# Moving the remainder of two query pieces of the second batch from VectorE to ScalarE and GpSimd

A Trainium2 kernel in raw Bass, reviewed for correctness before it was run.

## The reference

~~~python
import numpy as np
import jax
import jax.numpy as jnp
def _softmax(x, axis=-1):
    return jax.nn.softmax(x, axis=axis)
def _gelu(x):
    return jax.nn.gelu(x, approximate=True)
def _silu(x):
    return jax.nn.silu(x)
def _sigmoid(x):
    return jax.nn.sigmoid(x)
def _layernorm(x, axis=-1, eps=1e-05):
    m = jnp.mean(x, axis=axis, keepdims=True)
    v = jnp.var(x, axis=axis, keepdims=True)
    return (x - m) / jnp.sqrt(v + eps)
def _scatter_add(tgt, idx, src, axis=0):
    return tgt.at[idx].add(src)
def _segment_sum(src, seg, n):
    return jax.ops.segment_sum(src, seg, n)
kernel_name = 'mk_sandwich_d1_jaxref_r4_fad10a'
def setup_inputs(seed: int=0):
    np.random.seed(seed)
    _w = jnp.asarray
    def _L0_attn_setup():
        import jax, jax.numpy as jnp
        import numpy as np
        N_EMBD = 256
        N_HEAD = 16
        HEAD_DIM = N_EMBD // N_HEAD
        LATENT_DIM = N_EMBD // 2
        B, T = (4, 512)
        key = jax.random.key(seed)
        ks = jax.random.split(key, 5)
        def init(k, fan_in, fan_out):
            bound = 1.0 / np.sqrt(fan_in)
            return jax.random.uniform(k, (fan_in, fan_out), jnp.float32, -bound, bound)
        return {'x': jax.random.normal(ks[0], (B, T, N_EMBD), jnp.float32), 'Wc_down': init(ks[1], N_EMBD, LATENT_DIM), 'Wq_up': init(ks[2], LATENT_DIM, N_EMBD), 'Wkv_up': init(ks[3], LATENT_DIM, 2 * HEAD_DIM), 'Wc_proj': init(ks[4], N_EMBD, N_EMBD)}
    _L0_attn_in = _L0_attn_setup()
    def _L0_ffn_setup():
        import jax, jax.numpy as jnp
        import numpy as np
        E = 8
        D = 256
        F = 1024
        S, B = (512, 2)
        LN_EPS = 1e-05
        def _moe_forward(input_features, centroids, ln_g, ln_b, W1, b1, W2, b2):
            s, b, d = input_features.shape
            x = jnp.swapaxes(input_features, 0, 1).reshape(-1, d)
            logits = x.astype(jnp.float32) @ centroids.astype(jnp.float32).T
            assign = jnp.argmax(logits, axis=-1)
            onehot = jax.nn.one_hot(assign, E, dtype=x.dtype)
            disp = jnp.einsum('te,td->etd', onehot, x)
            mu = disp.mean(-1, keepdims=True)
            var = disp.var(-1, keepdims=True)
            xn = (disp - mu) * jax.lax.rsqrt(var + LN_EPS)
            xn = xn * ln_g[:, None, :] + ln_b[:, None, :]
            h = jax.nn.relu(jnp.einsum('etd,edf->etf', xn, W1) + b1[:, None, :])
            y = jnp.einsum('etf,efd->etd', h, W2) + b2[:, None, :]
            y = disp + y
            out = jnp.einsum('te,etd->td', onehot, y)
            return jnp.swapaxes(out.reshape(b, s, d), 0, 1)
        key = jax.random.key(seed)
        ks = jax.random.split(key, 8)
        scale_in = 1.0 / np.sqrt(D)
        scale_ff = 1.0 / np.sqrt(F)
        return {'input_features': jax.random.normal(ks[0], (S, B, D), dtype=jnp.float32), 'centroids': jax.random.normal(ks[1], (E, D), dtype=jnp.float32) * scale_in, 'ln_g': jnp.ones((E, D), dtype=jnp.float32), 'ln_b': jnp.zeros((E, D), dtype=jnp.float32), 'W1': jax.random.normal(ks[2], (E, D, F), dtype=jnp.float32) * scale_in, 'b1': jax.random.normal(ks[3], (E, F), dtype=jnp.float32) * 0.01, 'W2': jax.random.normal(ks[4], (E, F, D), dtype=jnp.float32) * scale_ff, 'b2': jax.random.normal(ks[5], (E, D), dtype=jnp.float32) * 0.01}
    _L0_ffn_in = _L0_ffn_setup()
    _d = {'L0_attn_x': _L0_attn_in['x'], 'L0_attn_Wc_down': _L0_attn_in['Wc_down'], 'L0_attn_Wq_up': _L0_attn_in['Wq_up'], 'L0_attn_Wkv_up': _L0_attn_in['Wkv_up'], 'L0_attn_Wc_proj': _L0_attn_in['Wc_proj'], 'L0_ffn_centroids': _L0_ffn_in['centroids'], 'L0_ffn_ln_g': _L0_ffn_in['ln_g'], 'L0_ffn_ln_b': _L0_ffn_in['ln_b'], 'L0_ffn_W1': _L0_ffn_in['W1'], 'L0_ffn_b1': _L0_ffn_in['b1'], 'L0_ffn_W2': _L0_ffn_in['W2'], 'L0_ffn_b2': _L0_ffn_in['b2']}
    _x0 = _d['L0_attn_x']
    _d['L0_attn_x'] = jax.random.normal(jax.random.fold_in(jax.random.key(seed), 1), (4, 1024, 256), dtype=_x0.dtype)
    del _x0
    return _d
def reference(L0_attn_x, L0_attn_Wc_down, L0_attn_Wq_up, L0_attn_Wkv_up, L0_attn_Wc_proj, L0_ffn_centroids, L0_ffn_ln_g, L0_ffn_ln_b, L0_ffn_W1, L0_ffn_b1, L0_ffn_W2, L0_ffn_b2):
    def _L0_attn_ref(x, Wc_down, Wq_up, Wkv_up, Wc_proj):
        import jax, jax.numpy as jnp
        import numpy as np
        N_EMBD = 256
        N_HEAD = 16
        HEAD_DIM = N_EMBD // N_HEAD
        LATENT_DIM = N_EMBD // 2
        B, T = (4, 512)
        Bsz, Tlen, C = x.shape
        latent = x @ Wc_down
        q = (latent @ Wq_up).reshape(Bsz, Tlen, N_HEAD, HEAD_DIM)
        kv = latent @ Wkv_up
        k, v = (kv[..., :HEAD_DIM], kv[..., HEAD_DIM:])
        scale = 1.0 / np.sqrt(HEAD_DIM)
        att = jnp.einsum('bthd,bsd->bhts', q, k) * scale
        causal = jnp.tril(jnp.ones((Tlen, Tlen), dtype=bool))
        att = jnp.where(causal[None, None], att, -jnp.inf)
        att = jax.nn.softmax(att, axis=-1)
        y = jnp.einsum('bhts,bsd->bthd', att, v).reshape(Bsz, Tlen, C)
        return y @ Wc_proj
    def _L0_ffn_ref(input_features, centroids, ln_g, ln_b, W1, b1, W2, b2):
        import jax, jax.numpy as jnp
        import numpy as np
        E = 8
        D = 256
        F = 1024
        S, B = (512, 2)
        LN_EPS = 1e-05
        def _moe_forward(input_features, centroids, ln_g, ln_b, W1, b1, W2, b2):
            s, b, d = input_features.shape
            x = jnp.swapaxes(input_features, 0, 1).reshape(-1, d)
            logits = x.astype(jnp.float32) @ centroids.astype(jnp.float32).T
            assign = jnp.argmax(logits, axis=-1)
            onehot = jax.nn.one_hot(assign, E, dtype=x.dtype)
            disp = jnp.einsum('te,td->etd', onehot, x)
            mu = disp.mean(-1, keepdims=True)
            var = disp.var(-1, keepdims=True)
            xn = (disp - mu) * jax.lax.rsqrt(var + LN_EPS)
            xn = xn * ln_g[:, None, :] + ln_b[:, None, :]
            h = jax.nn.relu(jnp.einsum('etd,edf->etf', xn, W1) + b1[:, None, :])
            y = jnp.einsum('etf,efd->etd', h, W2) + b2[:, None, :]
            y = disp + y
            out = jnp.einsum('te,etd->td', onehot, y)
            return jnp.swapaxes(out.reshape(b, s, d), 0, 1)
        return _moe_forward(input_features, centroids, ln_g, ln_b, W1, b1, W2, b2)
    x = L0_attn_x
    x = x + _layernorm(_L0_attn_ref(_layernorm(x, axis=-1), L0_attn_Wc_down, L0_attn_Wq_up, L0_attn_Wkv_up, L0_attn_Wc_proj), axis=-1)
    x = x + _layernorm(_L0_ffn_ref(_layernorm(x, axis=-1), L0_ffn_centroids, L0_ffn_ln_g, L0_ffn_ln_b, L0_ffn_W1, L0_ffn_b1, L0_ffn_W2, L0_ffn_b2), axis=-1)
    return x
_drawn_inputs = setup_inputs
def setup_inputs(seed=0):
    import zlib
    import numpy as np
    out = dict(_drawn_inputs(seed))
    spreads = {'L0_ffn_ln_g': (1.0, 0.2), 'L0_ffn_ln_b': (0.0, 0.311)}
    factors = {'L0_ffn_b1': 22.597, 'L0_ffn_b2': 8.0}
    for name, (base, spread) in spreads.items():
        noise = np.random.default_rng([zlib.crc32(name.encode()), seed]).standard_normal(out[name].shape)
        drawn = base * np.exp(spread * noise) if base else spread * noise
        out[name] = jnp.asarray(drawn.astype(out[name].dtype))
    for name, factor in factors.items():
        out[name] = (out[name] * factor).astype(out[name].dtype)
    return out
~~~

## The kernel before

This version passed the check below.

Parts that the change does not touch are left out, as marked.

~~~python
from contextlib import ExitStack
import concourse.bass as bass
import concourse.mybir as mybir
F32 = mybir.dt.float32
BF16 = mybir.dt.bfloat16
I32 = mybir.dt.int32
U32 = mybir.dt.uint32
ALU = mybir.AluOpType
ACT = mybir.ActivationFunctionType
AX = mybir.AxisListType.X
ds = bass.ds
P = 128
B, T, D = 4, 1024, 256
NTOK = B * T
NT = NTOK // P
TB = T // P
NH, HD = 16, 16
LAT = D // 2
GH = 4
NG = NH // GH
NQ = 512
QC = T // NQ
DC = D // P
EPS = 1e-5
SCALE = 1.0 / HD ** 0.5
LOWEST = -3.0e38
E, F = 8, 1024
FC = F // P
NPAR = 2 * DC + FC
NS = NT + E - 1
QPART = (0, 0, 0, 1, 1, 2)
KPART = (0, 1, 2, 0, 1, 0)
NR = len(QPART) * HD
KR = NR + 3
NB = B * NG
LATE = E - 2
QT = 4
RX = 4
OBT = 8
STEPS = [(c, j, max(0, j - c * (NQ // P)) * P) for c in range(QC) for j in range((c + 1) * (NQ // P))]
DIAG = [s for s, (c, j, off) in enumerate(STEPS) if j >= c * (NQ // P)]
LAST = len(STEPS) - 1
C0 = NQ // P - 1
PER = [max(1, NQ // (NQ - off) // 2 * 2) if NQ - off <= NQ // 2 else 1 for _, _, off in STEPS]
UNITS = [[tuple(range(h, h + per)) for h in range(0, GH, per)] for per in PER]
UNIT_AT = [sum(len(u) for u in UNITS[:s]) for s in range(len(STEPS) + 1)]
NU = UNIT_AT[-1]
RB = 4
RING = 4
STB = 3
SUMS = {0: (10,), 1: (11,), 3: (0,), 4: (1, 2), 5: (3,), 7: (4,), 8: (5,), 9: (6,), 10: (7,), 11: (8, 9)}
# ... lines 52 to 54 left out
BW = NQ // P
MS = GH * BW
# ... lines 57 to 66 left out
SETS = [max_units(c) for c in range(QC)]
MAXES = SETS[0] + SETS[1]
NM = len(MAXES)
SET_FIRST = [0, len(SETS[0])]
SET_LAST = [len(SETS[0]) - 1, NM - 1]
M_STEPS = 4
FIRST = ("k", "q00", "q01", "q10", "q11")
PIECES = {"q00": (0, 2), "q01": (0, 6), "k": (1, 3), "q10": (2, 2), "q11": (2, 6)}
ORDER = list(PIECES)
VALUES_AT = (1, 8)
KEPT = 2 * QC * HD
KEYS_AT = (1, 9)
def piece_no(b, name):
    return (b - 1) * len(ORDER) + ORDER.index(name)
def rows_of(name):
    return 2 * QC * HD if name == "k" else P
LEAD = 38
EARLY = 20
MIDDLE = 45
MLAT = 5
FIRST_MLAT = (4, 5)
# ... lines 88 to 114 left out
EVENTS, EVENT_AT = schedule()
TURN_AT = 3
CAST_BY_SCALAR = [EVENTS.index(("piece", 1, name)) for name in ("q00", "q01")]
LATE_AT = 4
PARTS_AT = 7
DONE = []
# ... lines 121 to 125 left out
DONE_AT = [DONE.index(event) + 1 for event in range(len(EVENTS))]
# ... lines 127 to 135 left out
def build(nc, x, Wc_down, Wq_up, Wkv_up, Wc_proj, centroids, ln_g, ln_b, W1, b1, W2, b2, out):
    nc.disable_value_cache = True
    with ExitStack() as ctx:
        sb = lambda name, shape, dt=F32: ctx.enter_context(nc.sbuf_tensor(name, shape, dt))
        sem = lambda name: ctx.enter_context(nc.semaphore(name))
        x1_rows = nc.dram_tensor("x1_rows", (NTOK, D), F32, kind="Internal").ap()
# ... lines 142 to 145 left out
        IDX = sb("IDX", [P, NS], I32)
        EX = sb("EX", [P, NS], I32)
# ... lines 148 to 152 left out
        Y = sb("Y", [P, NT * D])
        LT = sb("LT", [P, NTOK])
        LX = sb("LX", [P, NT, E])
# ... lines 156 to 159 left out
        PT = sb("PT", [P, NPAR, E])
# ... lines 161 to 163 left out
        G = thirds[0:E, 0:NPAR * P]
# ... lines 165 to 182 left out
def attention(nc, eps, eps2, spare, xv, Wc_down, Wq_up, Wkv_up, Wc_proj, centroids, ident, identb, Y, W1s, w1_v, w1_in,
              W2s, w2_v, w2_in, LT, LX, Wpx, xr_in, x1_rows, causal, thirds, lg, G, params, masks, IDX, EX, PT):
    below, ones, ints, intp = masks
    with ExitStack() as ctx:
        sb = lambda name, shape, dt=F32: ctx.enter_context(nc.sbuf_tensor(name, shape, dt))
        sem = lambda name: ctx.enter_context(nc.semaphore(name))
        psum = lambda name, shape, dt=F32: ctx.enter_context(nc.psum_tensor(name, shape, dt))
# ... lines 190 to 192 left out
        Q = W2s[:, 0:4, :].rearrange("p e f -> p (e f)").bitcast(BF16)\
            .rearrange("p (g c h q) -> p g c h q", g=NG, c=QC, h=GH)
        room_kv = sb("room_kv", [P, 4 * NQ])
        K = [room_kv[:, k * T // 2:(k + 1) * T // 2].bitcast(BF16) for k in range(2)]
        V = [room_kv[:, T + k * 2 * TB * HD:T + (k + 1) * 2 * TB * HD].rearrange("p (j d u) -> p j d u", j=TB, u=2)
# ... lines 198 to 202 left out
        MP = [sb(f"MP{k}", [P, QC + 1, MS]) for k in range(2)]
        mx = sb("mx", [P, MS])
        mr = sb("mr", [P, 2, MS])
        NMX = [sb(f"NMX{c}", [P, 3, MS], BF16) for c in range(QC)]
        MT = [sb(f"MT{c}", [3 * MS, P], BF16) for c in range(QC)]
# ... lines 208 to 215 left out
        q_in = [sem(f"q_in{g}") for g in range(NG)]
        def parts(name):
            if name == "k":
                return [t[:, :] for t in (K1, K2, K3)]
            c = int(name[-1])
            return [t[:, int(name[1]), c * NQ:(c + 1) * NQ] for t in (T1, T2, T3)]
        def weights(name):
            half = 2 * int(name[1])
            return WqT[:, half:half + 2, :, :].rearrange("p g d h -> p (g d h)")
        def piece(pe, b, name, bank):
            if name == "k":
                for c in range(QC):
# ... lines 228 to 247 left out
        W = QT * D
        X = Y
        XN = [W1s[:, 0, (2 + k) * F:(3 + k) * F].rearrange("p (i d) -> p i d", i=QT) for k in range(2)]
        XT = [W1s[:, c, e * F:(e + 1) * F].rearrange("p (c t) -> p c t", c=DC) for c, e in ((1, 2), (1, 3), (0, 5), (0, 1), (1, 1))]
        Wd = W1s[:, 0, 4 * F:4 * F + DC * LAT].rearrange("p (c n) -> p c n", c=DC)
        LC = W1s[:, 0, 4 * F + D:4 * F + D + NQ]
        Cn = W1s[0:E, 0, 4 * F + D + NQ:5 * F]
        SD = sb("SD", [P, NT])
        CT = sb("CT", [P, DC, 2 * HD])
# ... lines 257 to 293 left out
        HT = QT - 1
# ... lines 295 to 302 left out
        def norm_sync(sp):
# ... lines 304 to 311 left out
            def made(name, part):
                sp.wait_ge((first1, first2, first3)[part], FIRST.index(name) + 1)
            sp.wait_ge(ones_set, 6)
            for part in range(3):
# ... lines 316 to 319 left out
        def norm_gpsimd(pool):
# ... lines 321 to 335 left out
            def third(name):
                i, _, rest = spot(name)
                pool.wait_ge(first2, i + 1)
                pool.tensor_tensor(parts(name)[2], rest, parts(name)[1], ALU.subtract).then_inc(first3, 1)
            def part(t):
                pool.wait_ge(rstd, t + 1)
# ... lines 342 to 371 left out
        def norm_vector(dve):
# ... lines 373 to 396 left out
            def remainder(name):
                i, bank, rest = spot(name)
                dve.wait_ge(first1, i + 1)
                dve.tensor_tensor(rest, bank, parts(name)[0], ALU.subtract).then_inc(first_left, 1)
                if name == "k":
                    dve.tensor_copy(R1[KEPT:2 * KEPT, :], bank).then_inc(v_copied, 1)
            def norm(t):
                dve.wait_ge(rstd, t + 1)
# ... lines 405 to 420 left out
            remainder("k")
            remainder("q00")
            statistics(4, 1)
            remainder("q01")
            inverse(4, 1)
            norm(4)
# ... lines 427 to 461 left out
        def norm_tensor(pe):
# ... lines 463 to 466 left out
            def turn(t):
                past(pe, xt_copied, t - 1)
                for i in range(QT):
                    if i < HT:
                        pe.wait_ge(xn_dve, HT * t + i + 1)
                    else:
                        pe.wait_ge(xn_pool, (QT - HT) * t + i - HT + 1)
                    for c in range(DC):
# ... lines 475 to 477 left out
            def first(name):
# ... lines 479 to 481 left out
                past(pe, first_left, i - 1)
                if i == FIRST.index("k") + 2:
                    pe.wait_ge(v_copied, 1)
                piece(pe, 0, name, bank).then_inc(first_ready, 1)
            def c_turn():
                pe.wait_ge(c_step, 3)
# ... lines 488 to 495 left out
            first("k")
            first("q00")
            c_turn()
            down(pe, 2)
            turn(3)
            first("q01")
            down(pe, 3)
            x_parts(pe, 0)
# ... lines 504 to 514 left out
        def norm_scalar(act):
# ... lines 516 to 520 left out
            def x_copy(b):
                act.wait_ge(lx_ready, b + 1)
                act.activation(LC, lxp[b], ACT.Copy).then_inc(lx_copied, 1)
            def latent(t, k):
                act.wait_ge(lt_ready, t + 1)
                act.activation(LT[:, t * (QT * P):(t + 1) * (QT * P)], ltp[t], ACT.Copy).then_inc(lt_copied, 1)
            def second(name):
                i, _, rest = spot(name)
                act.wait_ge(first_left, i + 1)
                act.activation(parts(name)[1], rest, ACT.Copy).then_inc(first2, 1)
            def turned(t):
                act.wait_ge(xt_ready, t + 1)
                act.activation(XT[t % 5][:, :, :], xtp[t % 2][:, :, :], ACT.Copy).then_inc(xt_copied, 1)
            def c_copy():
                act.wait_ge(folds, 1)
                act.wait_ge(c_turned, 1)
                act.activation(CT[:, :, 0:E], lxp[0][:, 0:DC * E].rearrange("p (c e) -> p c e", c=DC),
                               ACT.Copy).then_inc(c_copied, 1)
            def first(name):
                i, bank, _ = spot(name)
                act.wait_ge(first_ready, i + 1)
                act.activation(parts(name)[0], bank, ACT.Copy).then_inc(first1, 1)
            root(0, 0)
            root(1, 1)
# ... lines 545 to 551 left out
            first("k")
            first("q00")
            second("k")
            latent(2, 0)
            second("q00")
            c_copy()
            turned(3)
            root(4, 1)
            first("q01")
            second("q01")
            latent(3, 1)
            x_copy(0)
# ... lines 564 to 571 left out
            first("q11")
            x_copy(1)
            second("q11")
            latent(5, 1)
            turned(6)
            turned(7)
            latent(6, 0)
            x_copy(2)
            return latent, x_copy
        PR = [W2s[:, 4 + k, :].rearrange("p (h q) -> p h q", h=GH) for k in range(RB - 1)]
        late = [W1s[:, c, LATE * F:E * F].rearrange("p (h q) -> p h q", h=GH) for c in range(DC)]
        PR.append(late[0])
        OS, DEN = [late[1][:, c, :] for c in range(QC)], [late[1][:, QC + c, :] for c in range(QC)]
        RC = [sb(f"RC{c}", [P, 2 * GH * NQ // P]) for c in range(QC)]
        den_rows = nc.dram_tensor("den_rows", (QC, 2 * GH, NQ), F32, kind="Internal").ap()
        YT = Y[:, :].rearrange("p (c t) -> p c t", c=DC)
        ST = [bank[:, k, :] for k in range(STB)]
        OB = bank[:, STB, :]
        ring = [bank[:, k, :] for k in (6, 7, 5, 4)]
        ring_ready = sem("ring_ready")
        ring_done = sem("ring_done")
        part1 = sem("part1")
        part2 = sem("part2")
        part3 = sem("part3")
        m_in = [[sem(f"m_in{g}_{c}") for c in range(QC)] for g in range(NG)]
        merged = sem("merged")
        m_step = sem("m_step")
        nmx_ready = sem("nmx_ready")
        st_ready = sem("st_ready")
        exp_done = sem("exp_done")
        masked = sem("masked")
        pv_done = sem("pv_done")
        o_copied = sem("o_copied")
        o_out = [sem(f"o_out{c}") for c in range(QC)]
        inverted = sem("den_inverted")
        den_out = [sem(f"den_out{c}") for c in range(QC)]
        den_in = [sem(f"den_in{c}") for c in range(QC)]
        normed = sem("normed")
        wp_in = sem("wp_in")
        wp_step = sem("wp_step")
        wp_turned = sem("wp_turned")
        NQD = NT // QT
        rows = [rows_in(LT, k) for k in range(RX)]
        YC = Y[:, :].rearrange("p (c t) -> p c t", c=DC)
        square = [R1[:, k * D:(k + 1) * D] for k in range(2)]
        ssq = sb("ssq", [P, NT])
        sd2 = sb("sd2", [P, NT])
# ... lines 619 to 629 left out
        ROOT = 5
        SOON = 4
        CHOSEN = (4 * QT, 6 * QT, NT)
# ... lines 633 to 635 left out
        TE = NT + 1
# ... lines 637 to 654 left out
        OH = carve(E * TE // 2).bitcast(BF16).rearrange("p (e t) -> p e t", e=E)
# ... lines 656 to 669 left out
        exf = carve(NS)
        exc = R1[:, 0:NS * (E - 1)].rearrange("p (s e) -> p s e", e=E - 1)
        NQT = NT // OBT
        counts_q = Y[:, 0:OBT * P // 2].bitcast(BF16).rearrange("p (q t) -> p q t", t=OBT)
        counts_a = Y[:, NQ:NQ + OBT * NS // 2].bitcast(BF16).rearrange("p (a t) -> p a t", t=OBT)
        TQ = Y[:, 2 * NQ:2 * NQ + NT * P // 2].bitcast(BF16).rearrange("p (q t) -> p q t", t=NT)
        TA = Y[:, 6 * NQ:6 * NQ + NT * 3 * NS // 2].bitcast(BF16).rearrange("p (k a t) -> p k a t", k=3, t=NT)
# ... lines 677 to 689 left out
        def half_of(t):
            first = QT if t % 2 == 0 else 0
            return bank[:, first:first + QT, :]
        def pj(n):
# ... lines 694 to 714 left out
        MADE = 15
# ... lines 716 to 753 left out
        def route_scalar(act):
            for t in range(NQD):
                for n in range(QT * t, QT * (t + 1) if t else 0):
                    act.wait_ge(pj_ready, n + 1)
                    past(act, squared, n - 1)
# ... lines 759 to 841 left out
        def sort_vector(dve):
# ... lines 843 to 856 left out
            then(dve.tensor_tensor_scan(tend, ones[:, 0:E], tiles, 0.0, ALU.mult, ALU.add))
            then(dve.tensor_tensor(tbeg, tend, tiles, ALU.subtract))
            then(dve.scalar_tensor_tensor(out=full, in0=over(tbeg, [P, E, NT], 2), scalar=float(P),
                                          in1=slot, op0=ALU.mult, op1=ALU.add))
# ... lines 861 to 864 left out
            then(dve.tensor_copy(bf, low_int))
            then(dve.tensor_tensor(af, dest, bf, ALU.subtract))
            for h in range(NQT):
                ts = slice(h * OBT, (h + 1) * OBT)
# ... lines 869 to 885 left out
        def parts_sent(eng, b, name):
            if name == "k":
                eng.wait_ge(k_in, 16 * QC * len(QPART) * b)
            else:
                for g in (2 * int(name[1]), 2 * int(name[1]) + 1):
                    eng.wait_ge(q_in[g], 16 * QC * len(QPART) * b)
        @block.tensor
        def _(pe):
            def values(b, bank):
                pe.wait_ge(v_copied, b + 1)
                rows = slice(KEPT, 2 * KEPT)
                for i in range(BW):
                    last = pe.transpose(bank[:, i * KEPT:(i + 1) * KEPT], R1[rows, i * P:(i + 1) * P], ident[rows, rows])
                return last
            def neg_max(r, c, bank):
# ... lines 901 to 913 left out
            def event(k):
                kind, a, b = EVENTS[k]
                if k >= RING:
                    pe.wait_ge(ring_done, DONE_AT[k - RING])
                bank = ring[k % RING]
                if kind == "max":
                    last = maxes(a, b, bank)
                elif kind == "m":
                    last = neg_max(a, b, bank)
                elif kind == "values":
                    last = values(a, bank)
                else:
                    last = piece(pe, a, b, bank[0:rows_of(b), :])
                last.then_inc(ring_ready, 1)
            def scores(n, s, u):
# ... lines 929 to 940 left out
            def pv(n, s):
                c, j, off = STEPS[s]
                pe.wait_ge(exp_done, NU * n + UNIT_AT[s + 1])
                if s in DIAG:
                    pe.wait_ge(masked, len(DIAG) * n + DIAG.index(s) + 1)
                if j == 0:
                    pe.wait_ge(o_copied, QC * n + c)
                if s == 0 and n == 0:
                    pe.wait_ge(lx_done, B)
                if s == 0 and n % NG == 0:
                    pe.wait_ge(ring_done, DONE_AT[EVENTS.index(("values", n // NG, None))])
                for h in range(GH):
                    last = pe.matmul(OB[32 * h:32 * h + 32, off:NQ],
# ... lines 954 to 972 left out
            for n in range(NB):
                for s in range(len(STEPS)):
# ... lines 975 to 990 left out
                    if n == NB - 1 and s == TURN_AT:
                        pe.wait_ge(ring_done, len(DONE))
                        pe.wait_ge(wp_step, 4)
                        for c in range(DC):
                            for k in range(DC):
                                last = pe.transpose(ring[0][:, (DC * c + k) * P:(DC * c + k + 1) * P],
                                                    Wpx[:, c, k * P:(k + 1) * P], ident[:, :])
                        last.then_inc(wp_turned, 1)
                    if n == NB - 1 and s == TURN_AT + 2:
                        pe.wait_ge(wp_step, 5)
                        for c in range(DC):
                            for k in range(DC):
                                last = pe.matmul(ring[1][:, c * E:(c + 1) * E], R1[:, (DC * c + k) * P:(DC * c + k + 1) * P],
                                                 CT[:, k, 0:E], start=k == 0, stop=k == DC - 1)
                        last.then_inc(wp_turned, 1)
                    if n == NB - 1 and s > TURN_AT + 2 and s - TURN_AT - 3 < QT:
                        route_tensor(pe, s - TURN_AT - 3, s - TURN_AT - 2)
            for t in (LAST - 1, LAST):
                pv(NB - 1, t)
            route_tensor(pe, QT, NT)
            sort_tensor(pe)
        @block.scalar
        def _(act):
            def second(b, name):
                act.wait_ge(ring_done, DONE_AT[EVENTS.index(("piece", b, name))])
                parts_sent(act, b, name)
                act.activation(parts(name)[1], R1[0:rows_of(name), :], ACT.Copy).then_inc(part2, 1)
            def first_part(k):
                _, b, name = EVENTS[k]
                act.wait_ge(ring_ready, k + 1)
                parts_sent(act, b, name)
                act.activation(parts(name)[0], ring[k % RING][0:rows_of(name), :], ACT.Copy).then_inc(part1, 1)
            def out_copy(n, c):
                act.wait_ge(pv_done, len(STEPS) * n + (LAST if c else C0) + 1)
                past(act, o_out[c], 32 * n)
                act.activation(OS[c], OB[:, :], ACT.Copy).then_inc(o_copied, 1)
            latent, x_copy = norm_scalar(act)
            for n in range(NB):
                b, g = divmod(n, NG)
                for s, (c, j, off) in enumerate(STEPS):
                    t = len(STEPS) * n + s
                    if s == 2 and 0 < n < NB - 1:
                        out_copy(n - 1, 1)
                    for u in range(UNIT_AT[s], UNIT_AT[s + 1]):
                        heads = UNITS[s][u - UNIT_AT[s]]
                        act.wait_ge(st_ready, NU * n + u + 1)
                        if u == UNIT_AT[s] and t >= RB:
                            act.wait_ge(pv_done, t - RB + 1)
                        act.activation(PR[t % RB][:, heads[0]:heads[-1] + 1, off:NQ], unit_of(ST[(NU * n + u) % STB], s),
                                               ACT.Exp, scale=SCALE).then_inc(exp_done, 1)
                        for k in range(EVENT_AT[NU * n + u], EVENT_AT[NU * n + u + 1]):
                            if k in CAST_BY_SCALAR:
                                first_part(k)
                    if n == 0 and s == 0:
                        latent(N1 - 1, 1)
                    if n == 0 and s == 1:
                        x_copy(B - 1)
                    if s == C0 + 3 and n < NB - 1:
                        out_copy(n, 0)
                    for name in PIECES:
                        if (g, s - 1) == PIECES[name] and b < B - 1:
                            second(b + 1, name)
            out_copy(NB - 1, 1)
            route_scalar(act)
            sort_scalar(act)
        @block.vector
        def _(dve):
            def first_part(k, b, name):
                parts_sent(dve, b, name)
                dve.tensor_copy(parts(name)[0], ring[k % RING][0:rows_of(name), :]).then_inc(part1, 1)
            def residual(k):
                _, b, name = EVENTS[k]
                dve.wait_ge(part1, piece_no(b, name) + 1)
                dve.wait_ge(part3, piece_no(b, name))
                rows = rows_of(name)
                if name == "k":
                    dve.tensor_copy(R1[KEPT:KEPT + rows, :], ring[k % RING][0:rows, :]).then_inc(v_copied, 1)
                dve.tensor_tensor(R1[0:rows, :], ring[k % RING][0:rows, :], parts(name)[0], ALU.subtract)\
                   .then_inc(ring_done, 1)
            def values(k, b):
                v = ring[k % RING][:, 0:BW * KEPT].rearrange("p (i c u d) -> p c i u d", i=BW, c=QC, u=2)[:, :, :, 1, :]
                to = V[b % 2][:, :, :, 0].rearrange("p (c i) d -> p c i d", c=QC)
                past(dve, pv_done, len(STEPS) * NG * (b - 1))
                dve.tensor_copy(to, v).then_inc(ring_done, 1)
            def max_rows(k, r, c):
                b, g = divmod(r, NG)
                if r:
                    dve.wait_ge(m_in[(r - 1) % NG][c], 16 * ((r - 1) // NG + 1))
                dve.tensor_copy(MT[c][:, :], ring[k % RING][0:3 * MS, 0:P // 2].bitcast(BF16)).then_inc(ring_done, 1)
            def take_max(k, r, n):
                done = DONE_AT[k]
                chunks = MAXES[n]
                if n in SET_FIRST and r >= 2:
                    dve.wait_ge(nmx_ready, QC * (r - 2) + SET_FIRST.index(n) + 1)
                if any(chunk[-1] for chunk in chunks):
                    past(dve, ring_done, done - 2)
                at = 0
                for h, i, key, w, diag in chunks:
                    c = i // BW
                    dst = MP[r % 2][:, c + key, h * BW + i % BW:h * BW + i % BW + 1]
                    src = ring[k % RING][:, at:at + w]
                    if diag:
                        op = dve.tensor_tensor_reduce(junk[:, done % 2, at:at + w], src, causal[:, NQ - w:NQ], 1.0, LOWEST,
                                                      ALU.add, ALU.max, dst)
                    else:
                        op = dve.tensor_reduce(dst, src, AX, ALU.max)
                    at += w
                op.then_inc(ring_done, 1)
            def merge(k, r):
                dve.wait_ge(ring_done, DONE_AT[k])
                past(dve, nmx_ready, QC * r)
                dve.tensor_tensor(mx[:, :], MP[r % 2][:, 1, :], MP[r % 2][:, 2, :], ALU.max).then_inc(merged, 1)
# ... lines 1103 to 1105 left out
            def out_copy(n, c):
                dve.wait_ge(pv_done, len(STEPS) * n + (LAST if c else C0) + 1)
                dve.wait_ge(o_out[c], 32 * n)
                dve.tensor_copy(OS[c], OB[:, :]).then_inc(o_copied, 1)
# ... lines 1110 to 1118 left out
            def events(lo, hi):
                for k in range(lo, hi):
                    kind, a, b = EVENTS[k]
                    dve.wait_ge(ring_ready, k + 1)
                    if kind == "max":
# ... lines 1124 to 1126 left out
                    elif kind == "values":
                        values(k, a)
                    elif k not in CAST_BY_SCALAR:
                        first_part(k, a, b)
                    if k and EVENTS[k - 1][0] == "piece":
                        residual(k - 1)
                    if EVENTS[k][0::2] == ("max", SET_LAST[1]) and a == NB - 1:
                        merge(k, a)
                    if k and EVENTS[k - 1][0::2] == ("max", SET_LAST[1]) and EVENTS[k - 1][1] < NB - 1:
                        merge(k - 1, EVENTS[k - 1][1])
            norm_vector(dve)
            dve.wait_ge(masks_made, 6)
# ... lines 1139 to 1142 left out
            for n in range(NB):
                for s in range(len(STEPS)):
                    lo, hi = EVENT_AT[NU * n + UNIT_AT[s]], EVENT_AT[NU * n + UNIT_AT[s + 1]]
                    behind = 2 if n == 0 and s == 2 else 0
                    events(lo, hi - behind)
                    if behind:
# ... lines 1149 to 1154 left out
                    if n == NB - 1 and s == TURN_AT + 1:
                        dve.wait_ge(wp_turned, 1)
                        dve.tensor_copy(R1[:, :], ring[0]).then_inc(wp_step, 1)
                    if n == NB - 1 and s == TURN_AT + 3:
                        dve.wait_ge(wp_turned, 2)
                        dve.tensor_copy(Wpx[:, :, D:D + E], ring[1][:, 0:DC * E].rearrange("p (c e) -> p c e", c=DC))\
                            .then_inc(wp_step, 1)
                    if n == NB - 1 and s == C0 + 3:
                        out_copy(n, 0)
                    if n == NB - 1 and s > TURN_AT + 3 and s - TURN_AT - 4 < QT:
                        square_vector(dve, s - TURN_AT - 4)
                    if s == C0 + 6 and n % 2:
                        inverse(n, 0)
                    if s == 7 and n and n % 2 == 0:
                        inverse(n - 1, 1)
            route_vector(dve, 0, 1)
            inverse(NB - 1, 1)
            route_vector(dve, 1, NQD)
            sort_vector(dve)
        @block.gpsimd
        def _(pool):
            def third(b, name, left):
                pool.wait_ge(part2, piece_no(b, name) + 1)
                parts_sent(pool, b, name)
                _, p2, p3 = parts(name)
                pool.tensor_tensor(p3, left, p2, ALU.subtract).then_inc(part3, 1)
            def split_max(r, c):
                k = EVENTS.index(("max", r, SET_LAST[c]))
                pool.wait_ge(ring_done, DONE_AT[k])
                if r:
                    pool.wait_ge(ring_ready, EVENTS.index(("m", r - 1, c)) + 1)
                if c:
                    pool.wait_ge(merged, r + 1)
                alone(pool, spare)
                base = M_STEPS * (QC * r + c)
                step = [0]
                def then(op):
                    step[0] += 1
                    op.then_inc(m_step, 1)
                    pool.wait_ge(m_step, base + step[0])
                n0, n1, n2 = (NMX[c][:, a, :] for a in range(3))
                top = mx[:, :] if c else MP[r % 2][:, 0, :]
                then(pool.tensor_scalar(n0, top, -1.0, None, ALU.mult))
                then(pool.tensor_tensor(mr[:, 0, :], top, n0, ALU.add))
# ... lines 1199 to 1204 left out
                y = YT[:, g // 2, b * T + c * NQ:b * T + (c + 1) * NQ]
                pool.tensor_tensor(y, y, DEN[c], ALU.mult).then_inc(normed, 1)
            def splits(lo, hi):
                for k in range(lo, hi):
                    kind, r, n = EVENTS[k]
                    if kind == "max" and n in SET_LAST:
                        split_max(r, SET_LAST.index(n))
            norm_gpsimd(pool)
            splits(0, EVENT_AT[0])
            for n in range(NB):
                b, g = divmod(n, NG)
                for s in range(len(STEPS)):
                    t = len(STEPS) * n + s
                    if s in DIAG:
                        off = STEPS[s][2]
                        pool.wait_ge(exp_done, NU * n + UNIT_AT[s + 1])
                        alone(pool, spare)
                        p = PR[t % RB][:, :, off:off + P]
                        pool.affine_select(out=p, in_=p, compare_op=ALU.is_ge, fill=0.0, base=0,
                                           pattern=[[0, GH], [1, P]], channel_multiplier=-1).then_inc(masked, 1)
                    splits(EVENT_AT[NU * n + UNIT_AT[s]], EVENT_AT[NU * n + UNIT_AT[s + 1]])
                    for name in PIECES:
                        if (g, s - 2) == PIECES[name] and b < B - 1:
                            third(b + 1, name, R1[0:rows_of(name), :])
                    if s == 1 and n and n % 2 == 0:
                        normalise(n - 1, 0)
                    if s == LAST and n and n % 2 == 0:
                        normalise(n - 1, 1)
            normalise(NB - 1, 0)
            route_masks(pool)
            normalise(NB - 1, 1)
        @block.sync
        def _(sp):
            def keys(b):
                for part, made in enumerate((part1, part2, part3)):
                    sp.wait_ge(made, piece_no(b, "k") + 1)
                    send_keys(sp, b, part)
            def queries(b, g):
                for part, made in enumerate((part1, part2, part3)):
                    if b:
                        sp.wait_ge(made, piece_no(b, f"q{g // 2}1") + 1)
                    send_queries(sp, g, part)
            def send_max(r, c):
                b, g = divmod(r, NG)
                sp.wait_ge(ring_done, DONE_AT[EVENTS.index(("m", r, c))])
                sp.dma_start(Q[NR:NR + 3, g, c, :, :].rearrange("a h q -> a (h q)"), MT[c][:, :]).then_inc(m_in[g][c], 16)
            def send_out(n, c):
# ... lines 1252 to 1266 left out
            def sends(lo, hi):
                for k in range(lo, hi):
                    kind, r, c = EVENTS[k]
                    if kind == "m":
                        send_max(r, c)
# ... lines 1272 to 1274 left out
            for n in range(NB):
                b, g = divmod(n, NG)
                for s in range(len(STEPS)):
                    if n == 0 and s in (5, 9):
                        queries(0, 2 if s == 5 else 3)
                    if s == 4 and n == 1:
                        sp.wait_ge(lt_copied, N1)
                        sp.wait_ge(first3, len(FIRST))
                        sp.wait_ge(lx_done, B)
                    if s == 4 and n == NB - 3:
                        sp.dma_start(Wpx[:, :, 0:D], Wc_proj.rearrange("(c p) n -> p c n", p=P)).then_inc(wp_in, 16)
                        for last in (("piece", B - 1, "q11"), ("values", B - 1, None)):
                            sp.wait_ge(ring_ready, EVENTS.index(last) + 1)
                        for g in range(NG):
                            sp.wait_ge(q_in[g], 16 * QC * len(QPART) * B)
# ... lines 1290 to 1328 left out
def experts(nc, spare, b2, ident, eps, eps2, Y, W1s, w1_in, W2s, w2_in, x1_rows, LT, IDX, EX, PT, first_x, out):
    with ExitStack() as ctx:
        sb = lambda name, shape, dt=F32: ctx.enter_context(nc.sbuf_tensor(name, shape, dt))
        sem = lambda name: ctx.enter_context(nc.semaphore(name))
        psum = lambda name, shape, dt=F32: ctx.enter_context(nc.psum_tensor(name, shape, dt))
        RING = 8
        FH = F // NQ
        b2s = sb("b2s", [P, E * D])
        XG = sb("XG", [P, D])
        X1, XF = Y[:, 0:RING * D], Y[:, RING * D:2 * RING * D]
        XN = sb("XNf", [P, D])
        XNT = sb("XNT", [P, 2 * DC * P])
        WS = LT[:, 0:DC * F].rearrange("p (c f) -> p c f", c=DC)
        HT = [LT[:, DC * F + k * F:DC * F + (k + 1) * F].rearrange("p (f t) -> p f t", f=FC) for k in range(2)]
        z1 = sb("z1", [P, D])
        on = sb("on", [P, D])
        O = sb("O", [P, D])
# ... lines 1346 to 1377 left out
        AHEAD = 3
# ... lines 1379 to 1384 left out
        def steps(eng, step, first, end):
# ... lines 1386 to 1390 left out
            for t in range(first + (end - first) // 2 * 2, NS):
                step(t, t % 2)
        def ring(buf, t):
            return buf[:, ds((t % RING) * D, D)]
        @block.sync
        def _(sp):
# ... lines 1397 to 1399 left out
        def _(pool):
            def gather(t):
                pool.wait_ge(x1_kept, t)
                alone(pool, spare)
                pool.tensor_copy(ig[:, :], IDX[:, ds(t, 1)]).then_inc(ig_set, 1)
                pool.wait_ge(ig_set, t - RING + 1)
                alone(pool, spare)
                pool.indirect_dma_start(out=XG[:, :], out_offset=None, in_=x1_rows[:, :],
                                        in_offset=bass.IndirectOffsetOnAxis(ap=ig[:, :], axis=0),
                                        bounds_check=NTOK - 1, oob_is_err=False).then_inc(gathered, 16)
            def keep(t):
                pool.wait_ge(gathered, 16 * (t - RING + 1))
                alone(pool, spare)
                pool.tensor_copy(ring(X1, t), XG[:, :]).then_inc(x1_kept, 1)
            def scatter(t):
                past(pool, scattered, 16 * t)
# ... lines 1416 to 1517 left out
        def _(dve):
# ... lines 1519 to 1524 left out
            def step(t, lo, hi, turn=True):
                k = t + AHEAD
                a, c = t + AHEAD, t - 1
                if lo == 0:
                    dve.wait_ge(y_ready, c + 1)
                    dve.wait_ge(biased, c + 1)
                    past(dve, on_ready, c)
                    dve.tensor_tensor(z1[:, :], yp[:, :], ring(XF, c), ALU.add).then_inc(z1_ready, 1)
                turned = expert(dve, t + 2) if turn else None
                at_once = isinstance(t, int) and t + 2 == 0
# ... lines 1535 to 1566 left out
                if hi == 2:
                    past(dve, xt_ready, a)
                    apply(1, 2, XN[:, :], ring(X1, a)).then_inc(xn_ready, 1)
                    apply(1, 1, ring(XF, a), ring(X1, a)).then_inc(xf_ready, 1)
                if lo == 0:
                    dve.wait_ge(on_ready, c + 1)
                    past(dve, scattered, 16 * c)
                    dve.tensor_tensor(O[:, :], on[:, :], ring(X1, c), ALU.add).then_inc(o_ready, 1)
                if not isinstance(t, int) or 0 <= t < NS:
                    e = expert(dve, t)
                    if isinstance(t, int) and t == 0:
                        dve.wait_ge(b2_in, 16)
                    dve.wait_ge(xf_ready, t + 1)
                    dve.tensor_tensor(ring(XF, t), ring(XF, t), b2s[:, ds(e * D, D)], ALU.add).then_inc(biased, 1)
            for t in range(-AHEAD, 2):
                step(t, *norms_of(t), t + 2 >= 0)
# ... lines 1583 to 1586 left out
_INS = ['L0_attn_x', 'L0_attn_Wc_down', 'L0_attn_Wq_up', 'L0_attn_Wkv_up', 'L0_attn_Wc_proj', 'L0_ffn_centroids',
        'L0_ffn_ln_g', 'L0_ffn_ln_b', 'L0_ffn_W1', 'L0_ffn_b1', 'L0_ffn_W2', 'L0_ffn_b2']
_OUTS = [((4, 1024, 256), 'float32')]
def kernel(**inputs):
# ... lines 1591 to 1596 left out
    for name in _INS:
        a = _np.ascontiguousarray(inputs[name])
        arrays[f"in_{name}_dram"] = a
        args.append(nc.dram_tensor(f"in_{name}_dram", a.shape, _mybir.dt.from_np(a.dtype), kind="ExternalInput").ap())
    for i, (shape, dtype) in enumerate(_OUTS):
        dt = _mybir.dt.from_np(_np.dtype(dtype))
        args.append(nc.dram_tensor(f"out_{i}_dram", shape, dt, kind="ExternalOutput").ap())
# ... lines 1604 to 1608 left out
~~~

## The change

For the two pieces in `CAST_BY_SCALAR`, VectorE no longer computes the fp32 remainder out of PSUM. ScalarE copies the ring bank into `R1` right after it casts the first bf16 part, and GpSimd subtracts that part from `R1` in place, in `rest`. VectorE keeps only the hand-back of the ring slot: it waits for `kept` and increments `ring_done`, so the order of that count stays as scheduled. ScalarE's second part then starts from `rest_ready` instead of `ring_done`.

~~~diff
--- before.py
+++ after.py
@@ -589,8 +589,10 @@
         OB = bank[:, STB, :]
         ring = [bank[:, k, :] for k in (6, 7, 5, 4)]
         ring_ready = sem("ring_ready")
         ring_done = sem("ring_done")
+        kept = sem("kept")
+        rest_ready = sem("rest_ready")
         part1 = sem("part1")
         part2 = sem("part2")
         part3 = sem("part3")
         m_in = [[sem(f"m_in{g}_{c}") for c in range(QC)] for g in range(NG)]
@@ -1011,16 +1013,22 @@
             sort_tensor(pe)
         @block.scalar
         def _(act):
             def second(b, name):
-                act.wait_ge(ring_done, DONE_AT[EVENTS.index(("piece", b, name))])
+                k = EVENTS.index(("piece", b, name))
+                if k in CAST_BY_SCALAR:
+                    act.wait_ge(rest_ready, CAST_BY_SCALAR.index(k) + 1)
+                else:
+                    act.wait_ge(ring_done, DONE_AT[k])
                 parts_sent(act, b, name)
                 act.activation(parts(name)[1], R1[0:rows_of(name), :], ACT.Copy).then_inc(part2, 1)
             def first_part(k):
                 _, b, name = EVENTS[k]
                 act.wait_ge(ring_ready, k + 1)
                 parts_sent(act, b, name)
                 act.activation(parts(name)[0], ring[k % RING][0:rows_of(name), :], ACT.Copy).then_inc(part1, 1)
+                act.wait_ge(part3, piece_no(b, name))
+                act.activation(R1[0:rows_of(name), :], ring[k % RING][0:rows_of(name), :], ACT.Copy).then_inc(kept, 1)
             def out_copy(n, c):
                 act.wait_ge(pv_done, len(STEPS) * n + (LAST if c else C0) + 1)
                 past(act, o_out[c], 32 * n)
                 act.activation(OS[c], OB[:, :], ACT.Copy).then_inc(o_copied, 1)
@@ -1059,8 +1067,12 @@
                 parts_sent(dve, b, name)
                 dve.tensor_copy(parts(name)[0], ring[k % RING][0:rows_of(name), :]).then_inc(part1, 1)
             def residual(k):
                 _, b, name = EVENTS[k]
+                if k in CAST_BY_SCALAR:
+                    dve.wait_ge(kept, CAST_BY_SCALAR.index(k) + 1)
+                    dve.sem_inc(ring_done, 1)
+                    return
                 dve.wait_ge(part1, piece_no(b, name) + 1)
                 dve.wait_ge(part3, piece_no(b, name))
                 rows = rows_of(name)
                 if name == "k":
@@ -1172,8 +1184,12 @@
             route_vector(dve, 1, NQD)
             sort_vector(dve)
         @block.gpsimd
         def _(pool):
+            def rest(b, name):
+                pool.wait_ge(kept, CAST_BY_SCALAR.index(EVENTS.index(("piece", b, name))) + 1)
+                left = R1[0:rows_of(name), :]
+                pool.tensor_tensor(left, left, parts(name)[0], ALU.subtract).then_inc(rest_ready, 1)
             def third(b, name, left):
                 pool.wait_ge(part2, piece_no(b, name) + 1)
                 parts_sent(pool, b, name)
                 _, p2, p3 = parts(name)
@@ -1222,8 +1238,11 @@
                         p = PR[t % RB][:, :, off:off + P]
                         pool.affine_select(out=p, in_=p, compare_op=ALU.is_ge, fill=0.0, base=0,
                                            pattern=[[0, GH], [1, P]], channel_multiplier=-1).then_inc(masked, 1)
                     splits(EVENT_AT[NU * n + UNIT_AT[s]], EVENT_AT[NU * n + UNIT_AT[s + 1]])
+                    for name in ("q00", "q01"):
+                        if n == 0 and (g, s) == PIECES[name]:
+                            rest(1, name)
                     for name in PIECES:
                         if (g, s - 2) == PIECES[name] and b < B - 1:
                             third(b + 1, name, R1[0:rows_of(name), :])
                     if s == 1 and n and n % 2 == 0:
~~~

## The check

The check is the build for the chip, then a run in the instruction-level simulator with its race detector on. The run must end, and the outputs must be finite and agree with the reference within bounds. The ways it can end:

A. it passes
B. a data race: two accesses to the same memory (SBUF, PSUM or DRAM) that nothing orders, a PSUM bank conflict among them
C. a semaphore race: a wait that different increments can meet, or an increment or clear that is not ordered with a wait and can change what the wait sees
D. deadlock or hang: instructions wait on each other for ever, whether the build finds the cycle, the simulator stops, or the run times out
E. NaN or inf turns up in an output or on the way
F. wrong values: finite, but they differ from the reference by more than the check allows
G. a read of memory that was never written or still holds another tile's data, or an access out of bounds
H. the build refuses the kernel: no space, an operand or instruction that the hardware rules do not allow, or a check of the builder such as low-precision accumulation
I. the chip stops the program with an error

## The review, before the run

**R1.** The chain for a piece is: ScalarE copy (`kept`), GpSimd in-place subtract (`rest_ready`), ScalarE `second` (`part2`), GpSimd `third` (`part3`).
- Each link has a wait.
- The next ScalarE write waits `part3 >= piece_no`. That is 0 for q00 and 1 for q01, so q01 cannot overwrite q00's remainder.
- Piece "k" is still written by VectorE after `part3 >= 2`.
- Batch 0's value rows in `R1[KEPT:2*KEPT]` are read by PE in the event `("values", 0, None)`. It must precede `pv(0, 0)` and likely precedes the piece too. ScalarE waits `ring_ready >= k + 1`, and PE completes in order.

**First part.** `rest` reads `parts(name)[0]` after `kept`. That increment comes from a later ScalarE instruction than the cast, so in-order completion covers the cast. The same argument keeps VectorE's later `part1` increments behind ScalarE's two, now that VectorE waits `kept >= 2`.

**Counts.** `kept` and `rest_ready` each reach 2, have one producer each, and are waited at 1 and 2. `ring_done` still gets one increment per event.

**Deadlock.**
- GpSimd runs `rest` in steps 2 and 6. ScalarE makes `kept` in those same steps and runs `second` in steps 3 and 7. GpSimd runs `third` in steps 4 and 8.
- ScalarE's new wait for `part3 >= 1` in step 6 needs GpSimd's step 4 only.
- `pv` of step 3 needs the mask that GpSimd makes after `rest`, but `rest` needs ScalarE only up to step 2. No cycle was found.

**Layout and numerics.** `R1` is fp32, 128 by 512. GpSimd touches SBUF only. A subtract of a bf16 part from fp32 gives the same remainder as before, and in-place GpSimd operands already occur in `normalise`.

**Least trusted: the hand-back.** `residual` now does `dve.wait_ge(kept, ...)` and then `dve.sem_inc(ring_done, 1)`. Every other increment visible on `ring_done` rides on a VectorE instruction and fires when that instruction completes. Waits on exact values rely on those increments arriving in `DONE` order. A bare increment is sequencer work. The Trainium skill, "PSUM — Partial Sum Buffer", says the sequencer waits only for earlier instructions to be dispatched, so such an increment is not a completion signal.

`residual(k)` is called after event k+1 has been issued. Let `DONE_AT[k+1] = d`, so `DONE_AT[k] = d + 1`; if event k-1 is not itself a piece, it has d - 1.
- When the bare increment executes, the reductions of events k+1 and even k-1 may still be in flight.
- VectorE has waited on `ring_ready` and `kept`. Neither is tied to its own reductions finishing. The self-wait in `take_max` (`past(dve, ring_done, done - 2)`) covers at most d - 2.
- So `ring_done` can step to d - 1 or d through the bare increment instead of the reduction meant.

Who waits on those values:
- PE's event k+3 waits `DONE_AT[k-1] = d - 1` before it overwrites that bank.
- A diagonal `take_max` at d + 2 waits d before it reuses `junk[:, done % 2, ...]`.
- `split_max` may wait on one of them too.

PE's event k+4 waits d + 1, which needs both increments, so slot k itself is safe. PE's wait for d - 1 can be met by either increment, and the other waits can pass before the reduction meant has finished. The old `tensor_tensor(...).then_inc(ring_done, 1)` sat in VectorE's in-order queue and had no such problem. `kept` orders ScalarE's copy and says nothing of VectorE's earlier work. A wait on `ring_done >= DONE_AT[k] - 1` before the `sem_inc` would close it.

It passes only if the detector treats a sequencer increment as ordered behind the engine's earlier completions. The kernel's own same-engine waits suggest that it separates issue from completion. The same fault could also surface as a data race on a ring bank or `junk`.

Chances: A 28%, B 12%, C 50%, D 4%, E 0.5%, F 1%, G 0.5%, H 3.5%, I 0.5%.

Forecast: C

## The result

The version failed with a semaphore race.

~~~text
SemaphoreRace: DVE (I-6526) increments semaphore 159:ring_done from 41 to 42 and is not ordered after PE (I-383)'s wait for it >= 40, which can be met by DVE (I-12792) (incremented it to 40) and also by this update: on hardware the wait may pass after either.
~~~

## The repair

A later version passed the same check. Against the failing version:

~~~diff
--- before.py
+++ after.py
@@ -1064,18 +1064,19 @@
         @block.vector
         def _(dve):
             def first_part(k, b, name):
                 parts_sent(dve, b, name)
                 dve.tensor_copy(parts(name)[0], ring[k % RING][0:rows_of(name), :]).then_inc(part1, 1)
             def residual(k):
                 _, b, name = EVENTS[k]
                 if k in CAST_BY_SCALAR:
                     dve.wait_ge(kept, CAST_BY_SCALAR.index(k) + 1)
+                    dve.wait_ge(ring_done, DONE_AT[k] - 1)
                     dve.sem_inc(ring_done, 1)
                     return
                 dve.wait_ge(part1, piece_no(b, name) + 1)
                 dve.wait_ge(part3, piece_no(b, name))
                 rows = rows_of(name)
                 if name == "k":
                     dve.tensor_copy(R1[KEPT:KEPT + rows, :], ring[k % RING][0:rows, :]).then_inc(v_copied, 1)
                 dve.tensor_tensor(R1[0:rows, :], ring[k % RING][0:rows, :], parts(name)[0], ALU.subtract)\
                    .then_inc(ring_done, 1)
~~~

## Why

The fault is the new hand-back in `residual`: `dve.wait_ge(kept, CAST_BY_SCALAR.index(k) + 1)` followed by `dve.sem_inc(ring_done, 1)`. Before the change, this slot's count rode on `dve.tensor_tensor(...).then_inc(ring_done, 1)`, an instruction of VectorE's datapath queued behind the reductions of earlier events. The bare increment rides on no such instruction. The wait placed in front of it is for ScalarE's copy, and `kept` says nothing about VectorE's own unfinished work.

The message names an update from 41 to 42. It does not say which source line that is, but the bare increment fits and the repair acts on it. Then `DONE_AT[k]` is 42. Since `residual(k - 1)` in `events` runs after the next event's own instruction, `DONE_AT[k + 1]` is 41 if event k + 1 is not itself a piece. If events k - 1 and k - 2 are not pieces either, the count of event k - 1 is 40.

PE's `event` waits `ring_done` for `DONE_AT[k - RING]`, with `RING = 4`. Event k + 3 therefore waits for event k - 1, which is a wait for 40. This matches the wait in the message.

The bad order is as follows:
1. `ring_done` stands at 39, and the VectorE instructions meant to carry it to 40 and 41 are still unfinished.
2. `kept` has arrived, so the bare increment fires and the count reads 40.
3. PE's wait for 40 passes, although the instruction that should have made it 40 has not finished with its bank.

In the simulated run the increments arrived in the intended order: the message has one DVE instruction making 40 and this update making 42. The detector objects that the wait can be met by either.

The repair adds one line, `dve.wait_ge(ring_done, DONE_AT[k] - 1)`. With the numbers above this is a wait for 41. Every `ring_done` increment in the printed code is VectorE's, and exactly 41 of them come before this one in the scheduled order. When the wait passes, all of them have landed. The bare increment can then only be the step from 41 to 42, and it can no longer stand in for 40 or 41.

This cures the fault rather than silencing the check, because it puts the completion order back that the old `tensor_tensor` supplied. The `kept` wait stays necessary. It shows that ScalarE has finished copying bank k, which PE overwrites once 42 is reached.

The repair leaves alone the rest of the change: `rest`, `rest_ready`, the split wait in ScalarE's `second`, and ScalarE's copy into `R1`. The repaired version passed with all of them in place, so none of them had to change.

The evidence does not settle which of q00 and q01 was reported, or what kind of event PE's I-383 belongs to. It also does not show whether the other waiters on nearby values, such as the diagonal `take_max`, would have been reported next. The schedule that fixes the real `DONE_AT` values lies in left-out lines.

## On a chip

Harm is possible on a chip: PE could overwrite a ring bank while a VectorE reduction still reads it, giving wrong maxima or a PSUM collision error. This rests on the Trainium skill, "PSUM — Partial Sum Buffer", which says that semaphore operations run on the sequencer, which waits only for earlier instructions to be dispatched, and that two engines on one bank and quadrant collide. No chip run is shown.

## The review in hindsight

The review was right in letter and cause. The deciding step was to ask what the replacement increment completes: "`kept` orders ScalarE's copy and says nothing of VectorE's earlier work." It then put a number to the waiter, "PE's event k+3 waits `DONE_AT[k-1] = d - 1`", which with d = 41 gives the reported wait for 40. The wait it proposed, `ring_done >= DONE_AT[k] - 1`, is the one the repair added.

At least one step had no printed line behind it. In the deadlock paragraph, "ScalarE makes `kept` in those same steps" depends on `EVENT_AT`, whose schedule is left out. It should have been marked as assumed; the forecast of C did not hang on it, and the repaired version ran to the end.

## What to carry to other kernels

When work moves off an engine and leaves only a bare semaphore increment behind, check what the old instruction's completion also ordered. Unless a wait or an explicit drain in front of it covers them, such an increment is not a completion signal for the engine's earlier instructions, so on a semaphore whose waiters rely on exact counts it can stand in for a count that is still owed. Check that the increment waits for the count just below the one to be made, as well as for the other engine's signal. Check too that no increment other than the earlier ones can make up that count, as is the case here; otherwise that wait does not show that they have landed.
